# A change to a kernel

A Trainium2 kernel in Tile for eight cores. Each change is traced through the code before it is run; then its result is given, and at the end why.

## The inputs

From the reference program:

~~~python
kernel_name = 'mk_decoder_preln_d1_seqx_r4_81d2ee'
~~~

The reference program's inputs, by name, type and shape, before any split over the cores:

~~~text
x: bfloat16 [4, 512, 512]
ctx_2048: bfloat16 [4, 512, 512]
L0_attn_q_w: bfloat16 [512, 512]
L0_attn_q_b: bfloat16 [512]
L0_attn_k_w: bfloat16 [512, 512]
L0_attn_k_b: bfloat16 [512]
L0_attn_v_w: bfloat16 [512, 512]
L0_attn_v_b: bfloat16 [512]
L0_attn_o_w: bfloat16 [512, 512]
L0_attn_o_b: bfloat16 [512]
L0_ffn_W_up: bfloat16 [512, 512]
L0_ffn_W_down: bfloat16 [512, 512]
L0_ffn_W_gate: bfloat16 [8, 512]
L0_ffn_W_expert: bfloat16 [512, 512]
~~~

## The kernel

This version passes the check below. Parts that the changes do not touch are left out, as marked.

~~~python
import ml_dtypes
import numpy as np
import concourse.bass as bass
from concourse import mybir
from concourse.masks import make_identity
from concourse.kernels.custom_comms.operand import get_peer_info
from concourse.libnrt import ArmIdentity
from concourse.replica_groups import get_hbm_peer
BF = mybir.dt.bfloat16
F32 = mybir.dt.float32
AF = mybir.ActivationFunctionType
ALU = mybir.AluOpType
PAIR = ("core_a", "core_b")
SC = 32 ** -0.5
OWN0, OWN1, KA, KB = 0, 1, 2, 3
def input_shard_spec():
    rows = (("core_a", "core_b", "hbm"), None)
    return {"x": (PAIR, None, None), "ctx_2048": (PAIR, None, None),
            "L0_attn_o_w": rows, "L0_ffn_W_up": rows, "L0_ffn_W_down": rows}
def kernel(tc, ins, outs):
    nc = tc.nc
    x, cx, out = ins["x"], ins["ctx_2048"], outs[0]
    W = {k: ins["L0_attn_%s_w" % k] for k in "qkvo"}
# ... lines 24 to 40 left out
    ):
        xin = sb.tile([128, 2, 512], BF, name="xin")
        cin = sb.tile([128, 4, 512], BF, name="cin")
        wn = {}
        for k in ("k", "q", "v", "ex"):
            wn[k] = sb.tile([128, 4, 512], BF, name="wn_" + k)
        wsh = sb.tile([64, 3, 512], BF, name="wsh")
        wshT = sb.tile([128, 3, 4, 64], BF, name="wshT")
        wall = sb.tile([128, 8, 3, 4, 64], BF, name="wall")
        wupT = sb.tile([128, 4, 512], BF, name="wupT")
        wg = sb.tile([8, 512], BF, name="wg")
        qb = sb.tile([128, 4], BF, name="qb")
        kb = sb.tile([128, 4], BF, name="kb")
        vb = sb.tile([128, 512], BF, name="vb")
        ob = sb.tile([1, 512], BF, name="ob")
        gates = sb.tile([128, 2], F32, name="gates")
        zero = sb.tile([128, 512], BF, name="zero")
        nc.vector.memset(zero[:], 0.0)
        ones = sb.tile([1, 128], BF, name="ones")
        nc.vector.memset(ones[:], 1.0)
        def wload(eng, k, src, n=1):
            v = src[:, :].rearrange("(g p) f -> p g f", p=128)
            s = 4 // n
            for i in range(n):
                eng.dma_start(out=wn[k][:, i * s:(i + 1) * s, :], in_=v[:, i * s:(i + 1) * s, :])
        pid0 = nc.sync.partition_id()
# ... lines 67 to 74 left out
        warm = sb.tile([1, 1], F32, name="warm")
# ... lines 76 to 85 left out
        def mid_loads():
            nc.gpsimd.memset(cin[0:1, :, 0:1], 0.0)
            for p in range(4):
                nc.sync.dma_start(out=cin[:, p, :], in_=cx[0, bass.ds(offs[p], 128), :])
        def late_loads():
            nc.gpsimd.memset(wn["ex"][0:1, 0, 0:1], 0.0)
            wload(nc.sync, "ex", ins["L0_ffn_W_expert"])
        ident = sb.tile([128, 128], BF, name="ident")
        make_identity(nc, ident[:])
        mb = sb.tile([128, 2, 128], BF, name="mb")
        nc.gpsimd.memset(mb[:], 0.0)
        nc.gpsimd.affine_select(mb[:], mb[:], [[0, 2], [1, 128]], ALU.is_ge, -1e30, base=0, channel_multiplier=-1)
        mhalf = sb.tile([128, 2], F32, name="mhalf")
        nc.gpsimd.memset(mhalf[:], -0.5)
        vaug = sb.tile([128, 2, 16, 33], BF, name="vaug")
        vaugR = sb.tile([128, 2, 16, 33], BF, name="vaugR")
        caug = sb.tile([128, 4, 16, 33], BF, name="caug")
        nc.gpsimd.memset(vaug[:, :, :, 32:33], 1.0)
        nc.gpsimd.memset(caug[:, :, :, 32:33], 1.0)
        vbg = sb.tile([128, 2, 16, 33], BF, name="vbg")
        cag = sb.tile([128, 16, 33], BF, name="cag")
        cbg = sb.tile([128, 16, 33], BF, name="cbg")
        hv = nc.vector.partition_id() % 2
        qsel_off = 128 - hv * 128
        early = sb.tile([1, 1], BF, name="early")
        nc.vector.tensor_copy(early[:], zero[0:1, bass.ds(qsel_off, 1)])
        def stats(parts, st=None):
            mv = wk.tile([128, 2], F32, name="mv", bufs=4)
            if st is None:
                st = wk.tile([128, len(parts), 6], F32, name="st%d" % len(parts), bufs=4)
                for i, s in enumerate(parts):
                    nc.vector.bn_stats(out=st[:, i, :], in_=s)
            nc.vector.bn_aggr(out=mv[:], in_=st[:].rearrange("p a b -> p (a b)"))
            ve = wk.tile([128, 1], F32, name="ve", bufs=4)
            nc.vector.tensor_scalar(ve[:], mv[:, 1:2], 1e-5, None, ALU.add)
            rs = wk.tile([128, 1], F32, name="rs", bufs=4)
            nc.gpsimd.tensor_tensor(rs[:], ve[:], mhalf[:, 0:1], ALU.pow)
            return mv, rs
        def dummy(dst, n=1):
            for i in range(n):
                nc.tensor.matmul(dst, zero[:, 0:128], zero[:])
        def transpose4(dst, srcs, eng, tag="m", nd=0):
            t = ps.tile([128, 4, 128], BF, name=tag)
            for i, s in enumerate(srcs):
                nc.tensor.transpose(t[:, i, :], s, ident[:])
            if eng == "act":
                nc.scalar.copy(dst, t[:])
            else:
                nc.vector.tensor_copy(dst, t[:])
        def chunks(ap):
            return [ap[:, c * 128:(c + 1) * 128] for c in range(4)]
        wT = {k: sb.tile([128, 4, 512], BF, name="wT_" + k) for k in ("k", "q", "v")}
        WT = {k: wall[:, :, i].rearrange("p r c o -> p c r o") for i, k in enumerate(("o", "up", "dn"))}
        def wtrans(k, g, eng):
            transpose4(wT[k][:, :, g * 128:(g + 1) * 128], chunks(wn[k][:, g, :]), eng)
        def wtrans2(k, a, eng, tag):
            t = ps.tile([128, 2, 4, 128], BF, name=tag)
            for g in range(2):
                for c in range(4):
                    nc.tensor.transpose(t[:, g, c, :], wn[k][:, 2 * a + g, c * 128:(c + 1) * 128], ident[:])
            dst = wT[k][:].rearrange("p c (g o) -> p g c o", g=4)[:, 2 * a:2 * a + 2]
            if eng == "act":
                nc.scalar.copy(dst, t[:])
            else:
                nc.vector.tensor_copy(dst, t[:])
        def trans16(dst, src, engs):
            t = ps.tile([128, 4, 4, 128], BF, name="s")
            for g in range(4):
                for c in range(4):
                    nc.tensor.transpose(t[:, g, c, :], src[:, g, c * 128:(c + 1) * 128], ident[:])
            for a in range(2):
                d = dst.rearrange("p c (g o) -> p g c o", g=4)[:, 2 * a:2 * a + 2]
                if engs[a] == "act":
                    nc.scalar.copy(d, t[:, 2 * a:2 * a + 2])
                else:
                    nc.vector.tensor_copy(d, t[:, 2 * a:2 * a + 2])
        xT = sb.tile([128, 4, 256], BF, name="xT")
        KT = sb.tile([128, 4, 256], BF, name="KT")
        KTR = sb.tile([128, 4, 256], BF, name="KTR")
        KTB = sb.tile([128, 4, 128], BF, name="KTB")
        QT = sb.tile([128, 4, 256], BF, name="QT")
        QS = sb.tile([128, 4, 128], BF, name="QS")
        cT = sb.tile([128, 4, 512], BF, name="cT")
        x2T = sb.tile([128, 4, 256], BF, name="x2T")
        def four(blocks, gp, rp, diag, nd, sel=False, pre=None):
            s = ps.tile([128, 2, 512], F32, name="s")
# ... lines 172 to 184 left out
            pt = wk.tile([128, 4, 2, 128], BF, name="p1", bufs=8)
            nc.scalar.activation(pt[:], s[:].rearrange("p i (g t q) -> p (i g) t q", g=2, t=2), AF.Exp, scale=SC)
            return pt
        def blk(tile, p):
            return lambda rr, g: tile[rr, g, p * 128:p * 128 + 128]
        def s1(gp, rp, sel):
            return four(((blk(KT, 0), blk(QT, 0)), (blk(KTB, 0), blk(QS, 0))), gp, rp, 0, 0, sel)
        def s2(gp, rp, nd=0):
            return four(((blk(KT, 0), blk(QT, 1)), (blk(KT, 1), blk(QT, 1))), gp, rp, 1, nd, True)
        def s3(gp, rp, sel, nd=0):
            return four(((blk(cT, 0), blk(x2T, 0)), (blk(cT, KA), blk(x2T, 0))), gp, rp, 0, nd, sel)
        def s5(rp, nd=0):
            s = ps.tile([128, 2, 512], F32, name="s")
            dummy(s[:, 0, :], nd)
            for g in range(4):
                for i in range(2):
                    rr = slice(32 * (2 * rp + i), 32 * (2 * rp + i) + 32)
                    nc.tensor.matmul(s[:, i, g * 128:g * 128 + 128], KTR[rr, g, 0:128], QT[rr, g, 128:256])
            pt = wk.tile([128, 8, 128], BF, name="p5")
            nc.scalar.activation(pt[:], s[:].rearrange("p i (g q) -> p (i g) q", g=4), AF.Exp, scale=SC)
            return pt
        def s4(g, rp, sel, nd=0):
            s = ps.tile([128, 2, 512], F32, name="s")
            dummy(s[:, 0, :], nd)
            for i in range(2):
                if not sel:
                    nc.tensor.matmul(s[:, i, 128:256], ident[:], mb[:, 0, :], start=True, stop=True)
            for p in range(4):
                for i in range(2):
                    rr = slice(32 * (2 * rp + i), 32 * (2 * rp + i) + 32)
                    nc.tensor.matmul(s[:, i, p * 128:p * 128 + 128], cT[rr, g, p * 128:p * 128 + 128], x2T[rr, g, 128:256], start=sel, stop=True, skip_group_check=not sel)
            pt = wk.tile([128, 2, 4, 128], BF, name="p4", bufs=8)
            nc.scalar.activation(pt[:].rearrange("p i t q -> p i (t q)"), s[:], AF.Exp, scale=SC)
            if sel:
                nc.gpsimd.affine_select(pt[:, :, OWN1, :], pt[:, :, OWN1, :], [[0, 2], [1, 128]], ALU.is_ge, 0.0, base=0, channel_multiplier=-1)
            return pt
        rls = [sb.tile([128, 2, 16], F32, name="rls%d" % q) for q in range(2)]
        oks = sb.tile([128, 2, 2, 16], BF, name="oks")
        onescol = sb.tile([128, 1], BF, name="onescol")
        nc.vector.memset(onescol[:], 1.0)
        flag = sb.tile([1, 1], mybir.dt.int32, name="flag")
        def check_rows(q):
            ge = wk.tile([128, 2, 16], F32, name="ge")
            nc.gpsimd.tensor_scalar(ge[:], rls[q][:], 1e-20, None, ALU.is_ge)
            le = wk.tile([128, 2, 16], F32, name="le")
            nc.gpsimd.tensor_scalar(le[:], rls[q][:], 1e20, None, ALU.is_le)
            nc.gpsimd.tensor_tensor(oks[:, q], ge[:], le[:], ALU.mult)
        def pv_mm(q, a, h0, nh, terms):
            acc = ps.tile([128, 512], F32, name="pv")
            av = acc[:, 0:nh * 33].rearrange("p (h d) -> p h d", d=33)
            for hi in range(nh):
                lst = terms(h0 + hi)
                for n, (l, rh) in enumerate(lst):
                    nc.tensor.matmul(av[:, hi, :], l, rh, start=n == 0, stop=n == len(lst) - 1)
            rl = rls[q][:, a, h0:h0 + nh].rearrange("p (h o) -> p h o", o=1)
            nc.vector.reciprocal(rl, av[:, :, 32:33])
            return av, rl
        def norm(dst, av, rl):
            nc.vector.tensor_tensor(dst.rearrange("p (h d) -> p h d", d=32), av[:, :, 0:32],
                                    rl.to_broadcast([128, rl.shape[1], 32]), ALU.mult)
        def t1of(p1, h):
            g, r = h // 4, h % 4
            return p1[g // 2, r // 2], (r % 2) * 2 + g % 2
        def terms_self(q, p1, p2, p5):
            def f(h):
                g, r = h // 4, h % 4
                t1, idx = t1of(p1, h)
                if q == 0:
                    lst = [(t1[:, idx, 0, :], vaug[:, OWN0, h, :])]
                else:
                    t2, _ = t1of(p2, h)
                    lst = [(t2[:, idx, p, :], vaug[:, p, h, :]) for p in (OWN0, OWN1)]
                    lst.append((p5[r // 2][:, (r % 2) * 4 + g, :], vaugR[:, 0, h, :]))
                lst.append((t1[:, idx, 1, :], vbg[:, q, h, :]))
                return lst
            return f
        def terms_x(q, p3, p4):
            def f(h):
                g, r = h // 4, h % 4
                if q == 0:
                    t, idx = t1of(p3, h)
                    return [(t[:, idx, 0, :], caug[:, OWN0, h, :]), (t[:, idx, 1, :], cag[:, h, :])]
                t = p4[g, r // 2]
                return ([(t[:, r % 2, p, :], caug[:, p, h, :]) for p in (OWN0, OWN1, KA)]
                        + [(t[:, r % 2, KB, :], cbg[:, h, :])])
            return f
        x2 = [sb.tile([128, 512], F32, name="x2_%d" % q) for q in range(2)]
# ... lines 272 to 274 left out
        def self_pv(q, hf, tf):
            if hf == 0:
                cts[q] = wk.tile([128, 512], BF, name="ct")
            av, rl = pv_mm(q, 0, hf * 8, 8, tf)
            norm(cts[q][:, hf * 256:(hf + 1) * 256], av, rl)
        def self_pre(q, nd=0):
            om[q] = ps.tile([128, 512], F32, name="m")
            dummy(om[q][:], nd)
        def self_T(q):
            ctT[q] = wk.tile([128, 4, 128], BF, name="ctT")
            transpose4(ctT[q][:], chunks(cts[q][:]), "dve", "pv")
        def self_res(q):
            nc.tensor.matmul(om[q][:], ident[:], xin[:, q, :], start=True, stop=False)
            nc.tensor.matmul(om[q][:], ones[:], ob[:], start=False, stop=False)
        def self_o(q):
            m = om[q]
            for c in range(4):
                nc.tensor.matmul(m[:], ctT[q][:, c, :], WT["o"][:, c], start=False, stop=c == 3)
            om[q] = (m, *stats([m[:]]))
        def self_norm(q):
            m, mv, rs = om[q]
            xn = wk.tile([128, 512], BF, name="xn2")
            nc.vector.tensor_scalar(xn[:], m[:], mv[:, 0:1], rs[:], ALU.subtract, ALU.mult)
            nc.scalar.copy(x2[q][:], m[:])
            return xn
        def self_tail_b(q, xn):
            transpose4(x2T[:, :, q * 128:(q + 1) * 128], chunks(xn[:]), "dve", "pv")
        mine0 = sb.tile([128, 512], BF, name="mine0")
        mine1 = [sb.tile([128, 256], BF, name="mine1%d" % n) for n in range(2)]
        mines = [sb.tile([128, 512 if n == 0 else 256], BF, name="mines%d" % n) for n in range(3)]
        every0 = sb.tile([128, 8, 512], BF, name="every0")
        every1 = [sb.tile([128, 8, 256], BF, name="every1%d" % n) for n in range(2)]
        x3s = [sb.tile([128, 512], F32, name="x3_%d" % q) for q in range(2)]
        wgT = sb.tile([128, 4, 8], BF, name="wgT")
        x3st = [sb.tile([128, 4, 6], F32, name="x3st_%d" % q) for q in range(2)]
        cas = {}
        def x_pv(q, h0, nh, tf):
            ca = wk.tile([128, nh * 32], F32, name="ca%d" % nh, bufs=4)
            av, rl = pv_mm(q, 1, h0, nh, tf)
            norm(ca[:], av, rl)
            cas[q, h0] = ca
        def x_add(q, h0, nh):
            sl = slice(h0 * 32, (h0 + nh) * 32)
            ca = cas[q, h0]
            nc.vector.tensor_tensor(x3s[q][:, sl], ca[:], x2[q][:, sl], ALU.add)
            for i in range(h0 // 4, (h0 + nh) // 4):
                nc.vector.bn_stats(out=x3st[q][:, i, :], in_=x3s[q][:, i * 128:(i + 1) * 128])
        def x_center(q):
            mv = wk.tile([128, 2], F32, name="mv", bufs=4)
            nc.vector.bn_aggr(out=mv[:], in_=x3st[q][:].rearrange("p a b -> p (a b)"))
            xc = wk.tile([128, 512], BF, name="xc")
            nc.vector.tensor_scalar(xc[:], x3s[q][:], mv[:, 0:1], None, ALU.subtract)
            ve = wk.tile([128, 1], F32, name="ve", bufs=4)
            nc.vector.tensor_scalar(ve[:], mv[:, 1:2], 1e-5, None, ALU.add)
            rs = wk.tile([128, 1], F32, name="rs", bufs=4)
            nc.gpsimd.tensor_tensor(rs[:], ve[:], mhalf[:, 0:1], ALU.pow)
            return xc, rs
        F = [{}, {}]
        def ffn_T(q, xc, rs, nd=0):
            f = F[q]
            f["rs"] = rs
            f["up"] = ps.tile([128, 4, 128], F32, name="m")
            dummy(f["up"][:].rearrange("p a b -> p (a b)"), nd)
            f["nT"] = wk.tile([128, 4, 128], BF, name="nT")
            transpose4(f["nT"][:], chunks(xc[:]), "dve", "pv")
        def ffn_lg(q):
            f, rs = F[q], F[q]["rs"]
            lg = ps.tile([128, 8], F32, name="pv")
            for c in range(4):
                nc.tensor.matmul(lg[:, 0:8], f["nT"][:, c, :], wgT[:, c, :], start=c == 0, stop=c == 3)
            f["top"] = wk.tile([128, 8], F32, name="top")
            nc.vector.max(out=f["top"][:], in_=lg[:, 0:8])
            f["nm"] = wk.tile([128, 1], F32, name="nm")
            nc.vector.tensor_scalar(f["nm"][:], f["top"][:, 0:1], rs[:], -1.0, ALU.mult, ALU.mult)
        cnt = [None]
        def flag_mm():
            cnt[0] = ps.tile([1, 64], F32, name="m")
            nc.tensor.matmul(cnt[0][:], onescol[:], oks[:].rearrange("p q a h -> p (q a h)"))
        def set_flag():
            low = wk.tile([1, 1], F32, name="low")
            nc.vector.tensor_reduce(low[:], cnt[0][:], mybir.AxisListType.X, ALU.min)
            nc.vector.tensor_scalar(flag[:], low[:], 127.5, None, ALU.is_lt)
        def warm_up(n):
            t = ps.tile([128, 512], F32, name="pv")
            dummy(t[:], n)
        def ffn_rw(q):
            f, rs = F[q], F[q]["rs"]
            rw = wk.tile([128, 2], F32, name="rw")
            z = wk.tile([128, 1], F32, name="z")
            nc.scalar.activation(rw[:], f["top"][:, 0:2], AF.Exp, bias=f["nm"][:], scale=rs[:], accum_out=z[:])
            f["rw"], f["z"] = rw, z
        def ffn_lg2(q):
            f, rs, rw, z = F[q], F[q]["rs"], F[q]["rw"], F[q]["z"]
            rz = wk.tile([128, 1], F32, name="rz")
            nc.vector.reciprocal(rz[:], z[:])
            nc.vector.tensor_scalar(rz[:], rz[:], rs[:], None, ALU.mult)
            rn = wk.tile([128, 2], F32, name="rn")
            f["sw"] = wk.tile([128, 1], F32, name="sw")
            nc.vector.tensor_scalar(rn[:], rw[:], rz[:], 0.0, ALU.mult, ALU.add, accum_out=f["sw"][:])
        def ffn_up(q, o0, o1):
            f = F[q]
            for o in range(o0, o1):
                for c in range(4):
                    nc.tensor.matmul(f["up"][:, o, :], wupT[:, c, o * 128:(o + 1) * 128], f["nT"][:, c, :], start=c == 0, stop=c == 3)
            if o1 == 4:
                f["hT"] = wk.tile([128, 4, 128], BF, name="hT")
                nc.scalar.activation(f["hT"][:], f["up"][:], AF.Relu)
        def ffn_ex(q, n=None, tag="s"):
            f = F[q]
            sl = slice(0, 512) if n is None else slice(n * 256, (n + 1) * 256)
            w = sl.stop - sl.start
            f["ex", n] = ex = ps.tile([128, w], F32, name=tag)
            for c in range(4):
                nc.tensor.matmul(ex[:], f["nT"][:, c, :], wn["ex"][:, c, sl], start=c == 0, stop=c == 3)
        def ffn_t1(q, n=None):
            f = F[q]
            sl = slice(0, 512) if n is None else slice(n * 256, (n + 1) * 256)
            f["t1", n] = wk.tile([128, sl.stop - sl.start], F32, name="t1_%d" % (n is None))
            nc.vector.scalar_tensor_tensor(f["t1", n][:], f["ex", n][:], f["sw"][:], x3s[q][:, sl], ALU.mult, ALU.add)
        def ffn_sum0():
            f = F[0]
            f["a"] = wk.tile([128, 512], F32, name="a0", bufs=1)
            nc.scalar.activation(f["a"][:], f["ex", None][:], AF.Copy, scale=f["sw"][:])
            f["t1", None] = wk.tile([128, 512], F32, name="t1_1", bufs=1)
            nc.gpsimd.tensor_tensor(f["t1", None][:], f["a"][:], x3s[0][:], ALU.add)
        def ffn_out0():
            f = F[0]
            f["d"] = wk.tile([128, 512], F32, name="d0", bufs=1)
            nc.scalar.activation(f["d"][:], f["dn", None][:], AF.Copy, scale=f["rs"][:])
            nc.gpsimd.tensor_tensor(mine0[:], f["d"][:], f["t1", None][:], ALU.add)
        def ffn_dn(q, n=None, tag="m"):
            f = F[q]
            r = slice(0, 8) if n is None else slice(4 * n, 4 * n + 4)
            f["dn", n] = dn = ps.tile([128, 64 * (r.stop - r.start)], F32, name=tag)
            for c in range(4):
                nc.tensor.matmul(dn[:], f["hT"][:, c, :], WT["dn"][:, c, r], start=c == 0, stop=c == 3)
        def ffn_out(q, n, dst):
            f = F[q]
            nc.vector.scalar_tensor_tensor(dst, f["dn", n][:], f["rs"][:], f["t1", n][:], ALU.mult, ALU.add)
        keep = sb.tile([128, 2, 2, 512], BF, name="keep")
        cs, csT = wn["k"], wn["q"]
        def slow_attention(a, q, dst):
            madd = wk.tile([128, 512], F32, name="madd", bufs=1)
            big = (1e30, 10000.0)[a]
            nc.vector.tensor_scalar(madd[:], keep[:, a, q], big, -big, ALU.mult, ALU.add)
            qt = (QT, x2T)[a]
            for hp in range(8):
                g = hp // 2
                s = ps.tile([128, 2, 512], F32, name="s")
                t = wk.tile([128, 2, 512], F32, name="st_s")
# ... lines 425 to 435 left out
                nm = wk.tile([128, 2], F32, name="nm_s")
                nc.vector.tensor_reduce(nm[:], t[:], mybir.AxisListType.X, ALU.max)
                nc.vector.tensor_scalar(nm[:], nm[:], -1.0, None, ALU.mult)
                p = wk.tile([128, 2, 512], BF, name="p_s")
                z = wk.tile([128, 2, 1], F32, name="z_s")
                for i in range(2):
                    nc.scalar.activation(p[:, i, :], t[:, i, :], AF.Exp, bias=nm[:, i:i + 1], accum_out=z[:, i, :])
                tp = ps.tile([128, 2, 4, 128], BF, name="m")
# ... lines 444 to 446 left out
                pT = wk.tile([128, 2, 4, 128], BF, name="pT_s")
                nc.scalar.copy(pT[:], tp[:])
                acc = ps.tile([128, 2, 32], F32, name="pv")
# ... lines 450 to 458 left out
        def slow_load(half):
            nc.sync.dma_start(out=keep[:], in_=keep_dram[bass.ds(half, 1)].rearrange("a p c q k -> (a p) c q k"))
            nc.sync.dma_start(out=cs[:], in_=cx[0].rearrange("(t p) f -> p t f", p=128))
        def slow_tile(q, dst):
            if q == 0:
                trans16(csT[:], cs[:], ("act", "dve"))
            cts[q] = wk.tile([128, 512], BF, name="ct")
            slow_attention(0, q, cts[q][:])
            self_pre(q)
            self_T(q)
            self_res(q)
            self_o(q)
            self_tail_b(q, self_norm(q))
            ca = wk.tile([128, 512], F32, name="ca_s", bufs=1)
            slow_attention(1, q, ca[:])
            nc.vector.tensor_tensor(x3s[q][:], ca[:], x2[q][:], ALU.add)
            for i in range(4):
                nc.vector.bn_stats(out=x3st[q][:, i, :], in_=x3s[q][:, i * 128:(i + 1) * 128])
            ffn_T(q, *x_center(q))
            ffn_lg(q)
            ffn_rw(q)
            ffn_up(q, 0, 4)
            ffn_lg2(q)
            for n in range(2):
                ffn_ex(q, n)
                ffn_t1(q, n)
                ffn_dn(q, n)
                ffn_out(q, n, dst[n])
        def kmm(g):
            mk = ps.tile([128, 256], F32, name="pv")
            for c in range(4):
                nc.tensor.matmul(mk[:], wT["k"][:, c, g * 128:(g + 1) * 128], xT[:, c, :], start=c == 0, stop=c == 3)
            nc.scalar.activation(KT[:, g, :], mk[:], AF.Identity, bias=kb[:, g:g + 1])
        def qmm(g):
            mq = ps.tile([128, 256], F32, name="m")
            for c in range(4):
                nc.tensor.matmul(mq[:], wT["q"][:, c, g * 128:(g + 1) * 128], xT[:, c, :], start=c == 0, stop=c == 3)
            nc.vector.tensor_scalar(QT[:, g, :], mq[:], qb[:, g:g + 1], None, ALU.add)
        def vmm(p):
            m = ps.tile([128, 512], F32, name=("pv", "m")[p % 2])
            for c in range(4):
                nc.tensor.matmul(m[:], xT[:, c, p * 128:(p + 1) * 128], wT["v"][:, c, :], start=c == 0, stop=c == 3)
            nc.vector.tensor_tensor(
                vaug[:, p, :, 0:32], m[:].rearrange("p (h d) -> p h d", d=32),
                vb[:].rearrange("p (h d) -> p h d", d=32), ALU.add)
        def ctx_cast(p):
            nc.gpsimd.tensor_copy(caug[:, p, :, 0:32], cin[:, p, :].rearrange("p (h d) -> p h d", d=32))
        def ctx2(a, eng, tag):
            t = ps.tile([128, 2, 4, 128], BF, name=tag)
            for g in range(2):
                for c in range(4):
                    nc.tensor.transpose(t[:, g, c, :], cin[:, 2 * a + g, c * 128:(c + 1) * 128], ident[:])
            dst = cT[:].rearrange("p c (g o) -> p g c o", g=4)[:, 2 * a:2 * a + 2]
            (nc.scalar.copy if eng == "act" else nc.vector.tensor_copy)(dst, t[:])
        ov = out[:, :, :].rearrange("b (t p) f -> p b t f", p=128)
        bufs = [(mine0, every0), (mine1[0], every1[0]), (mine1[1], every1[1])]
        with tc.collective(replica_groups=[list(range(8))], shared_outs=[b[:] for _, b in bufs] + [KTR[:], vaugR[:], wall[:]], sems=6) as cc:
            place = {}
            for k in range(128):
                place[ArmIdentity(k, n=128).logical] = ArmIdentity(k, n=128).pa
            def swap(dst, src, n):
                for arm in tc.SwitchCoreId([mybir.EngineType.Pool], n=128):
                    to = get_hbm_peer(arm.pa)
                    cc.remote_dma(dst, src, remote_sem=cc.sems[n], pid=to.peer_pid,
                                  routing_id=to.peer_routing_id, dma_engine_mask=to.peer_dma_mask)
                return 16
            def send(*ns, src=(mine0, *mine1)):
                for arm in tc.SwitchCoreId([mybir.EngineType.Pool], n=128):
                    rank = arm.logical % 8
                    to = get_peer_info(arm.pa, place[arm.logical - rank])
                    for n in ns if rank else ():
                        m, e = src[n], bufs[n][1]
                        cc.remote_dma(e[:, rank, :], m[:], remote_sem=cc.sems[n], pid=to.peer_pid,
                                      routing_id=to.peer_routing_id, dma_engine_mask=to.peer_dma_mask)
            def recv_store(n):
                e = bufs[n][1]
                for arm in tc.SwitchCoreId([mybir.EngineType.Pool], n=128):
                    base = arm.logical - arm.logical % 8
                    if arm.logical == base:
                        inc = sum(bin(get_peer_info(place[base + r], arm.pa).peer_dma_mask).count("1") for r in range(1, 8))
                        cc.wait_inc(cc.sems[n], inc, acquire=[e[:]])
                with tc.If(pid0 == 0):
                    m = bufs[n][0]
                    ev = e[:].rearrange("p (b h) f -> p b h f", h=2)
                    fs = slice((n - 1) * 256, n * 256) if n else slice(0, 512)
                    t0, t1 = (3, 2) if n else (0, 1)
                    nc.sync.dma_start(out=ov[:, 0, t0, fs], in_=m[:])
                    nc.sync.dma_start(out=ov[:, 1:, t0, fs], in_=ev[:, 1:, 0, :])
                    nc.sync.dma_start(out=ov[:, :, t1, fs], in_=ev[:, :, 1, :])
            with tc.manual_schedule(engines={mybir.EngineType.PE, mybir.EngineType.Pool, mybir.EngineType.DVE, mybir.EngineType.Activation}):
                wz = ps.tile([128, 512], F32, name="pv")
                for i in range(5):
                    nc.tensor.matmul(wz[:], zero[:, 0:128], zero[:])
                def select(pt, t):
                    nc.gpsimd.affine_select(pt[:, :, t, :], pt[:, :, t, :], [[0, 4], [1, 128]], ALU.is_ge, 0.0, base=0, channel_multiplier=-1)
                p1, p2, p3, p4 = {}, {}, {}, {}
                wtrans2("k", 0, "act", "m")
                dummy(wz[:], 2)
                wtrans2("k", 1, "act", "s")
                wtrans2("q", 0, "act", "m")
                st = wk.tile([128, 2, 6], F32, name="stx")
                mv = wk.tile([128, 2, 2], F32, name="mvx")
# ... lines 561 to 564 left out
                ve = wk.tile([128, 2], F32, name="vex")
                nc.vector.tensor_scalar(ve[:], mv[:, :, 1], 1e-5, None, ALU.add)
                rs = wk.tile([128, 2], F32, name="rsx")
                nc.gpsimd.tensor_tensor(rs[:], ve[:], mhalf[:], ALU.pow)
                xns = []
                for p in range(2):
                    xn = wk.tile([128, 512], BF, name="xn")
                    nc.vector.tensor_scalar(xn[:], xin[:, p, :], mv[:, p, 0:1], rs[:, p:p + 1], ALU.subtract, ALU.mult)
                    xns.append(xn)
                for p in range(2):
                    transpose4(xT[:, :, p * 128:(p + 1) * 128], chunks(xns[p][:]), "dve", "s")
                tw = ps.tile([128, 3, 4, 64], BF, name="m")
                for i in range(3):
                    for c in range(4):
                        nc.tensor.transpose(tw[:, i, c, :], wsh[:, i, c * 128:(c + 1) * 128], ident[0:64, 0:64])
                nc.vector.tensor_copy(wshT[:], tw[:])
                wtrans2("q", 1, "act", "m")
                for g in range(4):
                    kmm(g)
                swap(KTR[:].rearrange("p g t -> p (g t)"), KT[:].rearrange("p g t -> p (g t)"), 3)
                winc = cc.remote_dma_broadcast_einops(
                    wall[:].rearrange("p r i c o -> p r (i c o)"), wshT[:].rearrange("p i c o -> p (i c o)"),
                    remote_sem=cc.sems[5], repeat="R p f -> S p R f")
                mid_loads()
                qmm(0)
                qmm(1)
# ... lines 591 to 595 left out
                nc.vector.tensor_copy(QS[:], QT[:, :, bass.ds(qsel_off, 128)])
                select(p2[0, 0], 1)
                select(p2[0, 1], 1)
                wtrans2("v", 1, "dve", "pv")
                p2[1, 0] = s2(1, 0)
                p2[1, 1] = s2(1, 1)
                cc.wait_inc(cc.sems[3], 16, acquire=[KTR[:]])
                nc.vector.tensor_copy(KTB[:], KTR[:, :, bass.ds(qsel_off, 128)])
                select(p2[1, 0], 1)
                select(p2[1, 1], 1)
                vmm(0)
                p1[0, 0] = s1(0, 0, True)
                vmm(1)
                swap(vaugR[:].rearrange("p t h d -> p (t h d)"), vaug[:].rearrange("p t h d -> p (t h d)"), 4)
                late_loads()
                p1[0, 1] = s1(0, 1, True)
                select(p1[0, 0], 0)
                ctx2(0, "dve", "pv")
                select(p1[0, 1], 0)
                p1[1, 0] = s1(1, 0, True)
                ctx2(1, "dve", "m")
                gm = ps.tile([128, 4, 8], BF, name="pv")
                for c in range(4):
                    nc.tensor.transpose(gm[:, c, :], wg[:, c * 128:(c + 1) * 128], ident[0:8, 0:8])
                nc.vector.tensor_copy(wgT[:], gm[:])
                cc.wait_inc(cc.sems[4], 16, acquire=[vaugR[:]])
                for j in range(2):
                    nc.vector.tensor_scalar(vbg[:, j], vaugR[:, bass.ds(1 - hv, 1)].rearrange("p a h d -> p (a h) d"), gates[:, j:j + 1], None, ALU.mult)
                p1[1, 1] = s1(1, 1, False)
                select(p1[1, 0], 0)
                cc.wait_inc(cc.sems[5], winc, acquire=[wall[:]])
                for c in range(4):
                    nc.gpsimd.tensor_copy(wupT[:, c, :].rearrange("p (r o) -> p r o", o=64), WT["up"][:, c])
                tf = terms_self(0, p1, p2, None)
                self_pv(0, 0, tf)
# ... lines 631 to 638 left out
                self_o(0)
                nc.gpsimd.tensor_scalar(cag[:], caug[:, KA], gates[:, 0:1], None, ALU.mult)
                tf = terms_self(1, p1, p2, p5)
                self_pv(1, 0, tf)
# ... lines 643 to 646 left out
                self_tail_b(0, xn0)
                self_T(1)
                p3[0, 0] = s3(0, 0, True)
                p3[0, 1] = s3(0, 1, False)
                select(p3[0, 0], 0)
                self_o(1)
                p3[1, 0] = s3(1, 0, True)
                warm_up(1)
                tf = terms_x(0, p3, p4)
                x_pv(0, 0, 8, tf)
                p3[1, 1] = s3(1, 1, False)
                warm_up(3)
                select(p3[1, 0], 0)
                nc.gpsimd.tensor_scalar(cbg[:], caug[:, KB], gates[:, 1:2], None, ALU.mult)
                xn1 = self_norm(1)
                self_tail_b(1, xn1)
                x_add(0, 0, 8)
                x_pv(0, 8, 8, tf)
                x_add(0, 8, 8)
                p4[0, 0] = s4(0, 0, True)
                p4[0, 1] = s4(0, 1, True)
                warm_up(4)
                p4[1, 0] = s4(1, 0, True)
                xc, rs0 = x_center(0)
                p4[1, 1] = s4(1, 1, True, 1)
                ffn_T(0, xc, rs0)
                p4[2, 0] = s4(2, 0, False, 1)
                p4[2, 1] = s4(2, 1, False)
                ffn_lg(0)
                check_rows(0)
                tf = terms_x(1, p3, p4)
                x_pv(1, 0, 4, tf)
                x_add(1, 0, 4)
                p4[3, 0] = s4(3, 0, False)
                x_pv(1, 4, 4, tf)
                x_add(1, 4, 4)
                p4[3, 1] = s4(3, 1, False)
                x_pv(1, 8, 4, tf)
                x_add(1, 8, 4)
                ffn_up(0, 0, 4)
                ffn_rw(0)
                x_pv(1, 12, 4, tf)
                check_rows(1)
                x_add(1, 12, 4)
                xc, rs1 = x_center(1)
                ffn_lg2(0)
                ffn_ex(0)
                ffn_dn(0, None, "s")
                flag_mm()
                ffn_T(1, xc, rs1)
                set_flag()
                ffn_sum0()
                ffn_out0()
                ffn_lg(1)
                ffn_rw(1)
                ffn_up(1, 0, 4)
                ET = mybir.EngineType
                safe = nc.values_load(flag[:], engines=[ET.Pool], min_val=0, max_val=1)
                ffn_lg2(1)
                for n in range(2):
                    ffn_ex(1, n, "pv")
                    ffn_t1(1, n)
                    ffn_dn(1, n)
                    ffn_out(1, n, mine1[n][:])
                with tc.If(safe == 0):
                    cc.rebase()
                    send(0, 1, 2)
                for n in range(3):
                    recv_store(n)
                bad = nc.values_load(flag[:], engines=[ET.PE, ET.Activation, ET.DVE, ET.Pool, ET.SP], min_val=0, max_val=1)
                with tc.If(bad != 0):
                    slow_load(hs)
                    slow_tile(0, (mines[0][:, 0:256], mines[0][:, 256:512]))
                    slow_tile(1, (mines[1][:], mines[2][:]))
                    send(0, 1, 2, src=mines)
                    with tc.If(pid0 == 0):
                        nc.sync.dma_start(out=ov[:, 0, 0, :], in_=mines[0][:])
                        for n in range(2):
                            nc.sync.dma_start(out=ov[:, 0, 3, n * 256:(n + 1) * 256], in_=mines[1 + n][:])
~~~

## The check

Each version is built for the chip and then run in the instruction-level simulator with its race detector on. The run must end, and the outputs must be finite and agree with the reference within bounds. A version can fail by a data race, a semaphore race, a deadlock, NaN or inf, wrong values, a read of memory that it has not written, or a refusal by the build. The simulator fills memory that was never written with NaN and refuses most reads of bytes that still belong to an earlier tile. Tile gives a tile its slot at its first write; tiles of one tag take their slots in the order in which the code first writes them, while other ready work may be reordered; a deadlock over slots is found when the kernel is built.

## Change 1, to the kernel above

~~~diff
--- before.py
+++ after.py
@@ -224,11 +224,9 @@
         nc.vector.memset(onescol[:], 1.0)
         flag = sb.tile([1, 1], mybir.dt.int32, name="flag")
         def check_rows(q):
-            ge = wk.tile([128, 2, 16], F32, name="ge")
-            nc.gpsimd.tensor_scalar(ge[:], rls[q][:], 1e-20, None, ALU.is_ge)
             le = wk.tile([128, 2, 16], F32, name="le")
-            nc.gpsimd.tensor_scalar(le[:], rls[q][:], 1e20, None, ALU.is_le)
-            nc.gpsimd.tensor_tensor(oks[:, q], ge[:], le[:], ALU.mult)
+            nc.gpsimd.tensor_scalar(le[:], rls[q][:], 1e-20, 1e20, ALU.max, ALU.min)
+            nc.gpsimd.tensor_tensor(oks[:, q], le[:], rls[q][:], ALU.is_equal)
         def pv_mm(q, a, h0, nh, terms):
             acc = ps.tile([128, 512], F32, name="pv")
             av = acc[:, 0:nh * 33].rearrange("p (h d) -> p h d", d=33)
@@ -301,9 +299,9 @@
             transpose4(x2T[:, :, q * 128:(q + 1) * 128], chunks(xn[:]), "dve", "pv")
         mine0 = sb.tile([128, 512], BF, name="mine0")
         mine1 = [sb.tile([128, 256], BF, name="mine1%d" % n) for n in range(2)]
-        mines = [sb.tile([128, 512 if n == 0 else 256], BF, name="mines%d" % n) for n in range(3)]
-        every0 = sb.tile([128, 8, 512], BF, name="every0")
-        every1 = [sb.tile([128, 8, 256], BF, name="every1%d" % n) for n in range(2)]
+        mines0 = sb.tile([128, 512], BF, name="mines0")
+        mines1 = [sb.tile([128, 256], BF, name="mines1%d" % n) for n in range(2)]
+        every = [sb.tile([128, 8, 256], BF, name="every%d" % n) for n in range(4)]
         x3s = [sb.tile([128, 512], F32, name="x3_%d" % q) for q in range(2)]
         wgT = sb.tile([128, 4, 8], BF, name="wgT")
         x3st = [sb.tile([128, 4, 6], F32, name="x3st_%d" % q) for q in range(2)]
@@ -377,6 +375,8 @@
                 for c in range(4):
                     nc.tensor.matmul(f["up"][:, o, :], wupT[:, c, o * 128:(o + 1) * 128], f["nT"][:, c, :], start=c == 0, stop=c == 3)
             if o1 == 4:
+                if q == 0 and "rw" not in f:
+                    ffn_rw(0)
                 f["hT"] = wk.tile([128, 4, 128], BF, name="hT")
                 nc.scalar.activation(f["hT"][:], f["up"][:], AF.Relu)
         def ffn_ex(q, n=None, tag="s"):
@@ -391,17 +391,21 @@
             sl = slice(0, 512) if n is None else slice(n * 256, (n + 1) * 256)
             f["t1", n] = wk.tile([128, sl.stop - sl.start], F32, name="t1_%d" % (n is None))
             nc.vector.scalar_tensor_tensor(f["t1", n][:], f["ex", n][:], f["sw"][:], x3s[q][:, sl], ALU.mult, ALU.add)
-        def ffn_sum0():
+        def ffn_a0():
             f = F[0]
             f["a"] = wk.tile([128, 512], F32, name="a0", bufs=1)
             nc.scalar.activation(f["a"][:], f["ex", None][:], AF.Copy, scale=f["sw"][:])
+        def ffn_t0():
+            f = F[0]
             f["t1", None] = wk.tile([128, 512], F32, name="t1_1", bufs=1)
-            nc.gpsimd.tensor_tensor(f["t1", None][:], f["a"][:], x3s[0][:], ALU.add)
-        def ffn_out0():
+            nc.vector.tensor_tensor(f["t1", None][:], f["a"][:], x3s[0][:], ALU.add)
+        def ffn_d0():
             f = F[0]
             f["d"] = wk.tile([128, 512], F32, name="d0", bufs=1)
             nc.scalar.activation(f["d"][:], f["dn", None][:], AF.Copy, scale=f["rs"][:])
-            nc.gpsimd.tensor_tensor(mine0[:], f["d"][:], f["t1", None][:], ALU.add)
+        def ffn_y0():
+            f = F[0]
+            nc.vector.tensor_tensor(mine0[:], f["d"][:], f["t1", None][:], ALU.add)
         def ffn_dn(q, n=None, tag="m"):
             f = F[q]
             r = slice(0, 8) if n is None else slice(4 * n, 4 * n + 4)
@@ -511,8 +515,9 @@
             dst = cT[:].rearrange("p c (g o) -> p g c o", g=4)[:, 2 * a:2 * a + 2]
             (nc.scalar.copy if eng == "act" else nc.vector.tensor_copy)(dst, t[:])
         ov = out[:, :, :].rearrange("b (t p) f -> p b t f", p=128)
-        bufs = [(mine0, every0), (mine1[0], every1[0]), (mine1[1], every1[1])]
-        with tc.collective(replica_groups=[list(range(8))], shared_outs=[b[:] for _, b in bufs] + [KTR[:], vaugR[:], wall[:]], sems=6) as cc:
+        pieces = [mine0[:, 0:256], mine0[:, 256:512], mine1[0][:], mine1[1][:]]
+        slow_pieces = [mines0[:, 0:256], mines0[:, 256:512], mines1[0][:], mines1[1][:]]
+        with tc.collective(replica_groups=[list(range(8))], shared_outs=[e[:] for e in every] + [KTR[:], vaugR[:], wall[:]], sems=7) as cc:
             place = {}
             for k in range(128):
                 place[ArmIdentity(k, n=128).logical] = ArmIdentity(k, n=128).pa
@@ -522,29 +527,29 @@
                     cc.remote_dma(dst, src, remote_sem=cc.sems[n], pid=to.peer_pid,
                                   routing_id=to.peer_routing_id, dma_engine_mask=to.peer_dma_mask)
                 return 16
-            def send(*ns, src=(mine0, *mine1)):
+            def send(src):
                 for arm in tc.SwitchCoreId([mybir.EngineType.Pool], n=128):
                     rank = arm.logical % 8
                     to = get_peer_info(arm.pa, place[arm.logical - rank])
-                    for n in ns if rank else ():
-                        m, e = src[n], bufs[n][1]
-                        cc.remote_dma(e[:, rank, :], m[:], remote_sem=cc.sems[n], pid=to.peer_pid,
+                    for n in range(4) if rank else ():
+                        cc.remote_dma(every[n][:, rank, :], src[n], remote_sem=cc.sems[n], pid=to.peer_pid,
                                       routing_id=to.peer_routing_id, dma_engine_mask=to.peer_dma_mask)
-            def recv_store(n):
-                e = bufs[n][1]
+            def store_own(src):
+                nc.sync.dma_start(out=ov[:, 0, 0, :], in_=src[0])
+                for n in range(2):
+                    nc.sync.dma_start(out=ov[:, 0, 3, n * 256:(n + 1) * 256], in_=src[1 + n])
+            def recv(n):
                 for arm in tc.SwitchCoreId([mybir.EngineType.Pool], n=128):
                     base = arm.logical - arm.logical % 8
                     if arm.logical == base:
                         inc = sum(bin(get_peer_info(place[base + r], arm.pa).peer_dma_mask).count("1") for r in range(1, 8))
-                        cc.wait_inc(cc.sems[n], inc, acquire=[e[:]])
-                with tc.If(pid0 == 0):
-                    m = bufs[n][0]
-                    ev = e[:].rearrange("p (b h) f -> p b h f", h=2)
-                    fs = slice((n - 1) * 256, n * 256) if n else slice(0, 512)
-                    t0, t1 = (3, 2) if n else (0, 1)
-                    nc.sync.dma_start(out=ov[:, 0, t0, fs], in_=m[:])
-                    nc.sync.dma_start(out=ov[:, 1:, t0, fs], in_=ev[:, 1:, 0, :])
-                    nc.sync.dma_start(out=ov[:, :, t1, fs], in_=ev[:, :, 1, :])
+                        cc.wait_inc(cc.sems[n], inc, acquire=[every[n][:]])
+            def store(n):
+                ev = every[n][:].rearrange("p (b h) f -> p b h f", h=2)
+                fs = slice((n % 2) * 256, (n % 2) * 256 + 256)
+                t0, t1 = (3, 2) if n >= 2 else (0, 1)
+                nc.sync.dma_start(out=ov[:, 1:, t0, fs], in_=ev[:, 1:, 0, :])
+                nc.sync.dma_start(out=ov[:, :, t1, fs], in_=ev[:, :, 1, :])
             with tc.manual_schedule(engines={mybir.EngineType.PE, mybir.EngineType.Pool, mybir.EngineType.DVE, mybir.EngineType.Activation}):
                 wz = ps.tile([128, 512], F32, name="pv")
                 for i in range(5):
@@ -581,10 +586,10 @@
                 wtrans2("q", 1, "act", "m")
                 for g in range(4):
                     kmm(g)
-                swap(KTR[:].rearrange("p g t -> p (g t)"), KT[:].rearrange("p g t -> p (g t)"), 3)
+                swap(KTR[:].rearrange("p g t -> p (g t)"), KT[:].rearrange("p g t -> p (g t)"), 4)
                 winc = cc.remote_dma_broadcast_einops(
                     wall[:].rearrange("p r i c o -> p r (i c o)"), wshT[:].rearrange("p i c o -> p (i c o)"),
-                    remote_sem=cc.sems[5], repeat="R p f -> S p R f")
+                    remote_sem=cc.sems[6], repeat="R p f -> S p R f")
                 mid_loads()
                 qmm(0)
                 qmm(1)
@@ -599,14 +604,14 @@
                 wtrans2("v", 1, "dve", "pv")
                 p2[1, 0] = s2(1, 0)
                 p2[1, 1] = s2(1, 1)
-                cc.wait_inc(cc.sems[3], 16, acquire=[KTR[:]])
+                cc.wait_inc(cc.sems[4], 16, acquire=[KTR[:]])
                 nc.vector.tensor_copy(KTB[:], KTR[:, :, bass.ds(qsel_off, 128)])
                 select(p2[1, 0], 1)
                 select(p2[1, 1], 1)
                 vmm(0)
                 p1[0, 0] = s1(0, 0, True)
                 vmm(1)
-                swap(vaugR[:].rearrange("p t h d -> p (t h d)"), vaug[:].rearrange("p t h d -> p (t h d)"), 4)
+                swap(vaugR[:].rearrange("p t h d -> p (t h d)"), vaug[:].rearrange("p t h d -> p (t h d)"), 5)
                 late_loads()
                 p1[0, 1] = s1(0, 1, True)
                 select(p1[0, 0], 0)
@@ -618,12 +623,12 @@
                 for c in range(4):
                     nc.tensor.transpose(gm[:, c, :], wg[:, c * 128:(c + 1) * 128], ident[0:8, 0:8])
                 nc.vector.tensor_copy(wgT[:], gm[:])
-                cc.wait_inc(cc.sems[4], 16, acquire=[vaugR[:]])
+                cc.wait_inc(cc.sems[5], 16, acquire=[vaugR[:]])
                 for j in range(2):
                     nc.vector.tensor_scalar(vbg[:, j], vaugR[:, bass.ds(1 - hv, 1)].rearrange("p a h d -> p (a h) d"), gates[:, j:j + 1], None, ALU.mult)
                 p1[1, 1] = s1(1, 1, False)
                 select(p1[1, 0], 0)
-                cc.wait_inc(cc.sems[5], winc, acquire=[wall[:]])
+                cc.wait_inc(cc.sems[6], winc, acquire=[wall[:]])
                 for c in range(4):
                     nc.gpsimd.tensor_copy(wupT[:, c, :].rearrange("p (r o) -> p r o", o=64), WT["up"][:, c])
                 tf = terms_self(0, p1, p2, None)
@@ -647,31 +652,32 @@
                 self_tail_b(0, xn0)
                 self_T(1)
                 p3[0, 0] = s3(0, 0, True)
-                p3[0, 1] = s3(0, 1, False)
+                p3[0, 1] = s3(0, 1, True)
                 select(p3[0, 0], 0)
                 self_o(1)
+                select(p3[0, 1], 0)
                 p3[1, 0] = s3(1, 0, True)
+                warm_up(3)
+                p3[1, 1] = s3(1, 1, False)
+                select(p3[1, 0], 0)
+                nc.gpsimd.tensor_scalar(cbg[:], caug[:, KB], gates[:, 1:2], None, ALU.mult)
                 warm_up(1)
+                xn1 = self_norm(1)
+                self_tail_b(1, xn1)
                 tf = terms_x(0, p3, p4)
                 x_pv(0, 0, 8, tf)
-                p3[1, 1] = s3(1, 1, False)
-                warm_up(3)
-                select(p3[1, 0], 0)
-                nc.gpsimd.tensor_scalar(cbg[:], caug[:, KB], gates[:, 1:2], None, ALU.mult)
-                xn1 = self_norm(1)
-                self_tail_b(1, xn1)
+                p4[0, 0] = s4(0, 0, True)
                 x_add(0, 0, 8)
                 x_pv(0, 8, 8, tf)
+                p4[0, 1] = s4(0, 1, True)
                 x_add(0, 8, 8)
-                p4[0, 0] = s4(0, 0, True)
-                p4[0, 1] = s4(0, 1, True)
                 warm_up(4)
                 p4[1, 0] = s4(1, 0, True)
                 xc, rs0 = x_center(0)
                 p4[1, 1] = s4(1, 1, True, 1)
                 ffn_T(0, xc, rs0)
-                p4[2, 0] = s4(2, 0, False, 1)
-                p4[2, 1] = s4(2, 1, False)
+                p4[2, 0] = s4(2, 0, True, 1)
+                p4[2, 1] = s4(2, 1, True)
                 ffn_lg(0)
                 check_rows(0)
                 tf = terms_x(1, p3, p4)
@@ -684,24 +690,25 @@
                 x_pv(1, 8, 4, tf)
                 x_add(1, 8, 4)
                 ffn_up(0, 0, 4)
-                ffn_rw(0)
                 x_pv(1, 12, 4, tf)
                 check_rows(1)
+                ffn_lg2(0)
                 x_add(1, 12, 4)
+                ffn_ex(0)
+                flag_mm()
+                ffn_dn(0, None, "s")
+                set_flag()
                 xc, rs1 = x_center(1)
-                ffn_lg2(0)
-                ffn_ex(0)
-                ffn_dn(0, None, "s")
-                flag_mm()
+                ffn_a0()
+                ffn_d0()
+                ffn_t0()
                 ffn_T(1, xc, rs1)
-                set_flag()
-                ffn_sum0()
-                ffn_out0()
+                ffn_y0()
+                ET = mybir.EngineType
+                safe = nc.values_load(flag[:], engines=[ET.Pool], min_val=0, max_val=1)
                 ffn_lg(1)
                 ffn_rw(1)
                 ffn_up(1, 0, 4)
-                ET = mybir.EngineType
-                safe = nc.values_load(flag[:], engines=[ET.Pool], min_val=0, max_val=1)
                 ffn_lg2(1)
                 for n in range(2):
                     ffn_ex(1, n, "pv")
@@ -710,16 +717,22 @@
                     ffn_out(1, n, mine1[n][:])
                 with tc.If(safe == 0):
                     cc.rebase()
-                    send(0, 1, 2)
-                for n in range(3):
-                    recv_store(n)
+                    send(pieces)
+                for n in range(4):
+                    recv(n)
+                with tc.If(pid0 == 0):
+                    store(0)
+                    store(1)
+                    nc.sync.dma_start(out=ov[:, 0, 0, :], in_=mine0[:])
+                    store(2)
+                    for n in range(2):
+                        nc.sync.dma_start(out=ov[:, 0, 3, n * 256:(n + 1) * 256], in_=mine1[n][:])
+                    store(3)
                 bad = nc.values_load(flag[:], engines=[ET.PE, ET.Activation, ET.DVE, ET.Pool, ET.SP], min_val=0, max_val=1)
                 with tc.If(bad != 0):
                     slow_load(hs)
-                    slow_tile(0, (mines[0][:, 0:256], mines[0][:, 256:512]))
-                    slow_tile(1, (mines[1][:], mines[2][:]))
-                    send(0, 1, 2, src=mines)
+                    slow_tile(0, slow_pieces[0:2])
+                    slow_tile(1, slow_pieces[2:4])
+                    send(slow_pieces)
                     with tc.If(pid0 == 0):
-                        nc.sync.dma_start(out=ov[:, 0, 0, :], in_=mines[0][:])
-                        for n in range(2):
-                            nc.sync.dma_start(out=ov[:, 0, 3, n * 256:(n + 1) * 256], in_=mines[1 + n][:])
+                        store_own([mines0[:], mines1[0][:], mines1[1][:]])
~~~

### Trace

1. The diff, in order.
   - `check_rows`: the `ge` tile goes; `le` becomes a clamp and `oks` an equality test.
   - `mines`, `every0` and `every1` become `mines0`, `mines1` and four `every` tiles.
   - `ffn_up`: calls `ffn_rw(0)` before the Relu.
   - `ffn_sum0`/`ffn_out0` split into `ffn_a0`, `ffn_t0`, `ffn_d0`, `ffn_y0`; the two adds move from Pool to DVE.
   - `pieces` and `slow_pieces` appear; `sems=7`.
   - `send`, `store_own`, `recv`, `store` are rewritten around four pieces.
   - Swap semaphores go 3 to 4 and 4 to 5, the broadcast 5 to 6.
   - `s3(0,1)` and `s4(2,*)` get `sel=True`; x_pv, s4, self_norm(1) and the warm-ups are reordered.
   - The FFN tail is reordered; `safe` is loaded earlier.
   - Stores move into one `If`; the slow branch uses `slow_pieces`.

2. `check_rows`. With x in [1e-20, 1e20], max then min returns x and `is_equal` gives 1. For x = inf the clamp gives 1e20, which differs; for 0 it gives 1e-20, which differs; a NaN equals nothing. So the result matches the old product. `le` and `rls[q]` are both [128,2,16] F32 in SBUF, legal for Pool. Both Pool instructions cover all partitions in place by partition, so of `le` each core reads only what it wrote itself. `le` is written before it is read.

3. New tiles in bytes per partition. Old `every`: 8·512·2 + 2·8·256·2 = 16384. New: 4·8·256·2 = 16384. `mines0` + `mines1` is 1024 + 2·512, equal to the old `mines`. `ge` is gone. There is no growth.

4. Does any printed line still use an old name? `bufs[n]`, `every0`, `mines[...]` and `ffn_sum0` have all been replaced, and `recv_store` calls are gone. The left-out lines inside the schedule cannot be checked for this; the printed uses are complete in themselves.

5. Semaphores. Data pieces use 0..3 through `range(4)`. KTR: `swap(..., 4)` and `cc.wait_inc(cc.sems[4], 16, ...)`. vaugR: `swap(..., 5)` and `cc.sems[5], 16`. wall: `remote_sem=cc.sems[6]` and `cc.sems[6], winc`. Each index has one producer kind and one wait, and the highest, 6, fits `sems=7`. Could an early data piece fill the KTR wait? No, as 0..3 and 4 are distinct.

6. `send`. Rank 0 sends nothing (`for n in range(4) if rank else ()`). Rank 5, n = 2: `every[2][:, 5, :]` takes `src[2]`, which is `mine1[0][:]`, [128,256] to [128,256]. n = 0 takes `mine0[:, 0:256]`, the same shape. `recv(n)` sums the mask bits of ranks 1..7, and each rank sends one DMA per n, so increments equal the wait. A core takes either the safe send or the slow one, since both test the same `flag`; there is no double count.

7. `store`. n = 0: fs 0:256, t0,t1 = 0,1. n = 1: fs 256:512, 0,1. n = 2: fs 0:256, 3,2. n = 3: fs 256:512, 3,2. Rank r is (b,h) with r = 2b + h. `ev[:, 1:, 0, :]` covers ranks 2, 4, 6 and `ev[:, :, 1, :]` covers 1, 3, 5, 7. Slot 0, which nobody writes, is never read. Own rows come from `mine0` (tile row 0) and `mine1[n]` (row 3). All of `out` is covered once.

8. Are the stores ordered after the receives? `recv(n)` for 0..3 runs on Pool with `acquire=[every[n][:]]` before the `If` in code, so each SP read depends on that acquire. Delaying the stores to one `If` only costs time. The slow branch rewrites the same `ov` rows through `store_own`; DRAM write-after-write is tracked between those DMAs as accesses of one tensor.

9. Can a receive on rank 0 block for ever? A bad rank 5 sends only from its `If(bad != 0)` block. Ranks 1..7 skip the wait, as only `arm.logical == base` waits, so they reach that block without rank 0. No cycle across cores.

10. `sel` changes. `s3(0, 1, True)` leaves out the mask in `four` (partly left out) by its use elsewhere, and `select(p3[0, 1], 0)` is added after `self_o(1)`, before `x_pv(0, 0, 8, tf)`, the first reader. For `s4(2, i, True)` the affine_select on `OWN1` is inside `s4`. With `start=sel` true, each of the four p writes is a single matmul on its own 128 columns. The Trainium skill's PSUM page says `first_mm` clears bits, not data, so the earlier columns survive, and nothing accumulates onto them. The `dummy` in the same tile is overwritten.

11. Reordered attention. `p4[0, 0] = s4(...)` reads `x2T[..., 128:256]`, written by `self_tail_b(1, xn1)`, which now precedes it. `x_pv(0, 0, 8)` covers g = 0,1, needing p3[0,*] and `cag`, both earlier. `x_pv(0, 8, 8)` needs p3[1,*], also earlier. `x_add(0,...)` reads `x2[0]` from the first tile's norm. `cbg` is needed by q = 1 only.

12. Slots there. Tag `p1` has 8 slots for p2 (4), p1 (4), p3 (4); p3 reuses slots of p2 and p1 tiles, whose last readers are in the q = 1 self PV, before `self_T(1)`. Does Pool hold PE? Pool's order is select p3[0,0], the pow of self_o(1), select p3[0,1], select p3[1,0], cbg. The pow waits for PE's `self_o(1)`, which waits for no later Pool work. `warm_up` tiles on `pv` have no reader, so they free at once. No cycle closes.

13. `ffn_rw` inside `ffn_up`. `f["top"]` and `f["nm"]` come from `ffn_lg(0)`, earlier. In `slow_tile`, `ffn_rw(q)` precedes `ffn_up`, and "rw" is already in `F[0]`, so no second call. For q = 1 the guard is false and the explicit call stands. `ffn_lg2(0)` follows and reads `rw`, `z`.

14. FFN tail by engine. PE: ex(0) on `s`, cnt on `m`, dn on `s`, then nT(1). The two `s` tiles reuse slots of p4[3,*], freed by Exps that precede rw and Relu on ACT. ACT: Relu, a0, d0; a0 needs `sw` from `ffn_lg2(0)`, before it on DVE. DVE: lg2, x_add, set_flag, x_center(1), t0, nT copy, y0. Does set_flag wait on something behind itself on DVE? It needs cnt, which needs `oks`, which needs the reciprocal of `x_pv(1, 12, 4)`, earlier on DVE; PE's ex(0) before it needs only nT(0) and `wn["ex"]`. The wait ends.

15. `m` slots: om[0], om[1], up(0), cnt, up(1). om[1] is released by `self_norm(1)`, up(0) by the Relu. These come before their reusers' needs. cnt is released by set_flag, before `ffn_dn(1)`.

16. DVE adds: `a`, `x3s[0]`, `d`, `t1` are F32 in SBUF on 128 partitions from partition 0, output BF to `mine0`; legal, and the start quadrants match. `f["rs"]` lives in a 4-slot tag; after rs0 only rs1 is written on the fast path, so rs1 finds a free slot while d0 still needs rs0.

17. `safe` is loaded after `set_flag` wrote `flag`. Pool has nothing between that load and the `If`, so the early wait blocks no producer. `ET` is defined before both uses.

18. `slow_pieces[2:4]` is `mines1[0][:], mines1[1][:]`; `ffn_out` writes them before `send(slow_pieces)`, and `store_own` reads the same three tiles.

19. Weighing: no fault remains. The riskiest new access is the SP read of `every[n]` in the merged `If`, closed by `cc.wait_inc(cc.sems[n], inc, acquire=[every[n][:]])` with the increments of step 6. Next is the unmasked p3[0,1], closed by `select(p3[0, 1], 0)`. The forecast is a pass; residual doubt lies in the left-out lines and in slot counts not printed.

Verdict before the run: it passes the check (chance of passing: 86 in 100).

### Result

The version was refused by the build.

~~~text
AssertionError: tensor_tensor on nc.gpsimd: is_equal with in0 dt.float32, in1 dt.float32 and out dt.bfloat16 has no Pool-engine datapath: with a floating-point out the Pool engine runs only pow, or add, subtract and mult on floating-point inputs (neuron-cc: NCC_IBIR766 "the Pool engine only supports pow/add/subtract/mult for float TensorTensor", or NCC_IXCG966 / NCC_IXCG083 when in0 is a 32- or 64-bit integer); use nc.vector.tensor_tensor
~~~

## Trying a fix

The message names a `tensor_tensor` on `nc.gpsimd` with `is_equal`, both inputs float32 and the output bfloat16. That is the changed last line of `check_rows`: `le` and `rls[q]` are F32 tiles, `oks` is BF. With a floating-point output Pool runs only pow, add, subtract and mult, so the old `ALU.mult` of `ge` and `le` was accepted and the new comparison is not. Step 2 looked at shape and memory, not at the operation. The clamp before it is a `tensor_scalar` and was issued without a refusal. A repair can make the equality test on an engine that has it; the message names `nc.vector.tensor_tensor`. Moving this one instruction keeps the two-instruction check and the clamp on Pool. The other printed Pool `tensor_tensor` calls use pow.

~~~diff
--- before.py
+++ after.py
@@ -227,5 +227,5 @@
             le = wk.tile([128, 2, 16], F32, name="le")
             nc.gpsimd.tensor_scalar(le[:], rls[q][:], 1e-20, 1e20, ALU.max, ALU.min)
-            nc.gpsimd.tensor_tensor(oks[:, q], le[:], rls[q][:], ALU.is_equal)
+            nc.vector.tensor_tensor(oks[:, q], le[:], rls[q][:], ALU.is_equal)
         def pv_mm(q, a, h0, nh, terms):
             acc = ps.tile([128, 512], F32, name="pv")
~~~

The comparison now runs on DVE with the same operands, all starting at partition 0. The new risk is DVE waiting for Pool's clamp in a fixed order. That clamp needs reciprocals already issued on DVE, and the Pool work before it needs Exps of earlier `s4` calls and earlier DVE results, so no cycle appears. No tile or semaphore is added. Remaining doubt is a later fault in the reordered tail that the refusal hid. Chance of passing: 82 in 100.

The patched version passed the check.

The run confirms that the build accepts the equality test on DVE and that the patched version passes, though it was not run on a chip. The patch cures the fault. It gives up keeping both row-check instructions on Pool: DVE's in-order work now waits twice for Pool's clamp. The comparison could instead be mended on Pool with a `tensor_scalar` against each bound and a product, as before the change; that would give up the clamp.

## Why change 1 failed

What decides the case is which operations Pool's `tensor_tensor` has for the dtypes of its operands, a rule that the build's message states; shape and memory do not enter into it. The version before the change kept to it: its comparisons `ALU.is_ge` and `ALU.is_le` were `tensor_scalar` instructions against constants, and its only `tensor_tensor` in `check_rows` used `ALU.mult`.

On a chip. The build refuses this version, so no program exists and nothing reaches a chip.

The trace in hindsight. Step 2 went wrong. It tested the arithmetic of `ALU.max, ALU.min` and `is_equal`, then wrote that `le` and `rls[q]` "are both [128,2,16] F32 in SBUF, legal for Pool". Shape, dtype and memory were checked; whether Pool's `tensor_tensor` has the operation was assumed. The printed code gave a warning: in the kernel before the change every `nc.gpsimd.tensor_tensor` uses `ALU.pow`, `ALU.add` or `ALU.mult`, and the Pool comparisons in `check_rows` were all `tensor_scalar`. The new line was the only printed two-tensor comparison on Pool, and should have been left as the main doubt.

Step 19 carried the error on: its "no fault remains" is false, and the accesses that it ranks as riskiest are not what the build refused; the patched version leaves them as they were and passes. One smaller point was wrong. Step 8 says `recv(n)` "runs on Pool": by default `cc.wait_inc` executes nothing, and later accesses of `every[n]` wait.

To carry over. When a change gives a Pool `tensor_tensor` a new ALU operation, check that operation against the dtypes of inputs and output, separately from shape and memory; with a floating-point output, the message here allows only pow, or add, subtract and mult on floating-point inputs.
